# A change to a kernel

A Trainium2 kernel in Tile for eight cores. Each change is traced through the code before it is run; then its result is given, and at the end why.

## The reference

~~~python
import numpy as np
import jax
import jax.numpy as jnp
def _softmax(x, axis=-1):
    return jax.nn.softmax(x, axis=axis)
def _gelu(x):
    return jax.nn.gelu(x, approximate=True)
def _silu(x):
    return jax.nn.silu(x)
def _sigmoid(x):
    return jax.nn.sigmoid(x)
def _layernorm(x, axis=-1, eps=1e-05):
    m = jnp.mean(x, axis=axis, keepdims=True)
    v = jnp.var(x, axis=axis, keepdims=True)
    return (x - m) / jnp.sqrt(v + eps)
def _scatter_add(tgt, idx, src, axis=0):
    return tgt.at[idx].add(src)
def _segment_sum(src, seg, n):
    return jax.ops.segment_sum(src, seg, n)
kernel_name = 'mk_adj_preln_d2_adj_r2_700eb2'
def setup_float32(seed: int=0):
    np.random.seed(seed)
    _w = jnp.asarray
    def _rec_inputs():
        import jax
        import jax.numpy as jnp
        _gk = jax.random.key(0)
        x = -0.001003 + 1 * jax.random.normal(jax.random.fold_in(_gk, 1), (6144, 128), jnp.float32)
        _w = (1.0 + jnp.arange(6144, dtype=jnp.float32)) ** (-0.5)
        _w = _w / _w.mean()
        _pij = jnp.clip(0.000325521 * _w[:, None] * _w[None, :], 0.0, 1.0)
        _a = jax.random.uniform(jax.random.fold_in(_gk, 2), (6144, 6144)) < _pij
        _a = jnp.logical_or(_a, jnp.eye(6144, dtype=bool))
        _af = _a.astype(jnp.float32)
        _af = _af * jax.random.uniform(jax.random.fold_in(_gk, 3), (6144, 6144), jnp.float32, 0.05, 1)
        adj = _af
        return (x, adj)
    x, adj = _rec_inputs()
    def _L0_gnn_setup():
        import jax, jax.numpy as jnp
        import numpy as np
        TAU = 1.0
        EPS = 1e-10
        LN_EPS = 1e-05
        def _layernorm(x, g, b):
            m = jnp.mean(x, axis=-1, keepdims=True)
            v = jnp.mean((x - m) ** 2, axis=-1, keepdims=True)
            return (x - m) * jax.lax.rsqrt(v + LN_EPS) * g + b
        key = jax.random.key(0)
        N, D = (6144, 128)
        ks = jax.random.split(key, 12)
        s = 1.0 / np.sqrt(D)
        inp = {'x': jax.random.normal(ks[0], (N, D), jnp.float32), 'adj': jax.random.uniform(ks[1], (N, N), jnp.float32), 'u': jax.random.uniform(ks[2], (N, 2), jnp.float32), 'W1': jax.random.normal(ks[3], (D, D), jnp.float32) * s, 'b1': jnp.zeros((D,), jnp.float32), 'W2': jax.random.normal(ks[4], (D, D), jnp.float32) * s, 'b2': jnp.zeros((D,), jnp.float32), 'Wg': jax.random.normal(ks[5], (2 * D, D), jnp.float32) * s, 'bg': jnp.zeros((D,), jnp.float32), 'Wn': jax.random.normal(ks[6], (D, 2), jnp.float32) * s, 'bn': jnp.zeros((2,), jnp.float32), 'g_in': jnp.ones((D,), jnp.float32), 'b_in': jnp.zeros((D,), jnp.float32), 'g_out': jnp.ones((D,), jnp.float32), 'b_out': jnp.zeros((D,), jnp.float32)}
        return inp
    _L0_gnn_all = _L0_gnn_setup()
    _L0_gnn_in = {k: v for k, v in _L0_gnn_all.items() if k in ('u', 'W1', 'b1', 'W2', 'b2', 'Wg', 'bg', 'Wn', 'bn', 'g_in', 'b_in', 'g_out', 'b_out')}
    del _L0_gnn_all
    def _L1_gnn_setup():
        import jax, jax.numpy as jnp
        import numpy as np
        N, DIN, DOUT = (4096, 128, 128)
        NEG = -9000000000000000.0
        ALPHA = 0.2
        key = jax.random.key(0)
        kx, ka, kw, ks, kr = jax.random.split(key, 5)
        X = jax.random.normal(kx, (N, DIN), dtype=jnp.float32)
        A = (jax.random.uniform(ka, (N, N)) < 0.01).astype(jnp.float32)
        A = A.at[jnp.arange(N), jnp.arange(N)].set(1.0)
        lim_w = float(np.sqrt(6.0 / (DIN + DOUT)))
        W = jax.random.uniform(kw, (DOUT, DIN), jnp.float32, -lim_w, lim_w)
        b = jnp.zeros((DOUT,), jnp.float32)
        lim_a = float(np.sqrt(6.0 / (DOUT + 1)))
        a_s = jax.random.uniform(ks, (DOUT, 1), jnp.float32, -lim_a, lim_a)
        a_r = jax.random.uniform(kr, (DOUT, 1), jnp.float32, -lim_a, lim_a)
        return {'X': X, 'A': A, 'W': W, 'b': b, 'a_s': a_s, 'a_r': a_r}
    _L1_gnn_all = _L1_gnn_setup()
    _L1_gnn_in = {k: v for k, v in _L1_gnn_all.items() if k in ('W', 'b', 'a_s', 'a_r')}
    del _L1_gnn_all
    return {'x': x, 'adj': adj, 'L0_gnn_u': _L0_gnn_in['u'], 'L0_gnn_W1': _L0_gnn_in['W1'], 'L0_gnn_b1': _L0_gnn_in['b1'], 'L0_gnn_W2': _L0_gnn_in['W2'], 'L0_gnn_b2': _L0_gnn_in['b2'], 'L0_gnn_Wg': _L0_gnn_in['Wg'], 'L0_gnn_bg': _L0_gnn_in['bg'], 'L0_gnn_Wn': _L0_gnn_in['Wn'], 'L0_gnn_bn': _L0_gnn_in['bn'], 'L0_gnn_g_in': _L0_gnn_in['g_in'], 'L0_gnn_b_in': _L0_gnn_in['b_in'], 'L0_gnn_g_out': _L0_gnn_in['g_out'], 'L0_gnn_b_out': _L0_gnn_in['b_out'], 'L1_gnn_W': _L1_gnn_in['W'], 'L1_gnn_b': _L1_gnn_in['b'], 'L1_gnn_a_s': _L1_gnn_in['a_s'], 'L1_gnn_a_r': _L1_gnn_in['a_r']}
def reference_float32(x, adj, L0_gnn_u, L0_gnn_W1, L0_gnn_b1, L0_gnn_W2, L0_gnn_b2, L0_gnn_Wg, L0_gnn_bg, L0_gnn_Wn, L0_gnn_bn, L0_gnn_g_in, L0_gnn_b_in, L0_gnn_g_out, L0_gnn_b_out, L1_gnn_W, L1_gnn_b, L1_gnn_a_s, L1_gnn_a_r):
    import jax
    import jax.numpy as jnp
    def _L0_gnn_ref(x, adj, u, W1, b1, W2, b2, Wg, bg, Wn, bn, g_in, b_in, g_out, b_out):
        import jax, jax.numpy as jnp
        import numpy as np
        TAU = 1.0
        EPS = 1e-10
        LN_EPS = 1e-05
        def _layernorm(x, g, b):
            m = jnp.mean(x, axis=-1, keepdims=True)
            v = jnp.mean((x - m) ** 2, axis=-1, keepdims=True)
            return (x - m) * jax.lax.rsqrt(v + LN_EPS) * g + b
        residual = x
        x_norm = _layernorm(x, g_in, b_in)
        logits = x_norm @ Wn + bn
        gumbel = -jnp.log(-jnp.log(jnp.clip(u, EPS, 1.0)) + EPS)
        y_soft = jax.nn.softmax((logits + gumbel) / TAU, axis=-1)
        hard = jax.nn.one_hot(jnp.argmax(y_soft, axis=-1), 2, dtype=y_soft.dtype)
        y = hard + y_soft - jax.lax.stop_gradient(y_soft)
        gate = y[:, 1]
        sel_adj = adj * gate[:, None] * gate[None, :]
        view1 = x_norm
        view2 = sel_adj @ x_norm
        fusion_gate = jax.nn.sigmoid(jnp.concatenate([view1, view2], axis=-1) @ Wg + bg)
        fused = fusion_gate * (view1 @ W1 + b1) + (1.0 - fusion_gate) * (view2 @ W2 + b2)
        return _layernorm(fused + residual, g_out, b_out)
    def _L1_gnn_ref(X, A, W, b, a_s, a_r):
        import jax, jax.numpy as jnp
        import numpy as np
        N, DIN, DOUT = (4096, 128, 128)
        NEG = -9000000000000000.0
        ALPHA = 0.2
        H = X @ W.T + b
        s = H @ a_s
        r = H @ a_r
        e = jax.nn.leaky_relu(A * s + A * r.T, negative_slope=ALPHA)
        masked = jnp.where(A > 0, e, NEG)
        att = jax.nn.softmax(masked, axis=1)
        H_out = att @ H
        return H_out
    h = jnp.maximum(_layernorm(x, axis=-1), 0.0)
    x = x + _L0_gnn_ref(h, adj, L0_gnn_u, L0_gnn_W1, L0_gnn_b1, L0_gnn_W2, L0_gnn_b2, L0_gnn_Wg, L0_gnn_bg, L0_gnn_Wn, L0_gnn_bn, L0_gnn_g_in, L0_gnn_b_in, L0_gnn_g_out, L0_gnn_b_out)
    h = jnp.maximum(_layernorm(x, axis=-1), 0.0)
    x = x + _L1_gnn_ref(h, adj, L1_gnn_W, L1_gnn_b, L1_gnn_a_s, L1_gnn_a_r)
    return x
_drawn_inputs = setup_float32
def setup_float32(seed=0):
    import zlib
    import numpy as np
    out = dict(_drawn_inputs(seed))
    spreads = {'L0_gnn_b1': (0.0, 0.1),
     'L0_gnn_b2': (0.0, 0.1),
     'L0_gnn_bg': (0.0, 0.508),
     'L0_gnn_bn': (0.0, 0.1),
     'L0_gnn_g_in': (1.0, 0.2),
     'L0_gnn_b_in': (0.0, 0.1),
     'L0_gnn_g_out': (1.0, 0.2),
     'L0_gnn_b_out': (0.0, 0.1),
     'L1_gnn_b': (0.0, 0.1)}
    factors = {}
    for name, (base, spread) in spreads.items():
        noise = np.random.default_rng([zlib.crc32(name.encode()), seed]).standard_normal(out[name].shape)
        drawn = base * np.exp(spread * noise) if base else spread * noise
        out[name] = jnp.asarray(drawn.astype(out[name].dtype))
    for name, factor in factors.items():
        out[name] = (out[name] * factor).astype(out[name].dtype)
    return out
def setup_inputs():
    return {k: jnp.asarray(v).astype(jnp.bfloat16) for k, v in setup_float32(0).items()}
def reference(**inputs):
    out = reference_float32(**{k: v.astype(jnp.float32) for k, v in inputs.items()})
    return jax.tree.map(lambda v: v.astype(jnp.bfloat16), out)
~~~

## The kernel

This version passes the check below.

~~~python
import heapq
from concourse import mybir
import concourse.bass as bass
A = mybir.AluOpType
F = mybir.ActivationFunctionType
BF = mybir.dt.bfloat16
F32 = mybir.dt.float32
R8 = ("core_a", "core_b", "hbm")
NT = 6
NJ = 48
HW = 132
NA = 4
def input_shard_spec():
    return {"adj": (R8, None), "x": (R8, None), "L0_gnn_u": (R8, None)}
def row(ap):
    return ap.rearrange("(o d) -> o d", o=1)
def col(ap):
    return ap.rearrange("(d o) -> d o", o=1)
def kernel(tc, ins, outs):
    nc = tc.nc
    V, S, T, G, SP = nc.vector, nc.scalar, nc.tensor, nc.gpsimd, nc.sync
    adj, out = ins["adj"], outs[0]
    groups = [list(range(8))]
    with tc.sbuf_pool(name="const", bufs=1) as cp, tc.sbuf_pool(name="big", bufs=1) as big, \
            tc.sbuf_pool(name="ep", bufs=2) as ep, tc.sbuf_pool(name="l1", bufs=3) as l1:
        def kt(shape, dt, name):
            return cp.tile(shape, dt, name=name)
        AT = big.tile([128, NT, NJ, 128], BF, name="AT")
        NM = big.tile([128, NT, NJ, 128], BF, name="NM")
        zall = big.tile([128, 8 * NT * 128], BF, name="zall")
        zv = zall[:].rearrange("p (r t d) -> p r t d", r=8, t=NT)
        hall = [big.tile([128, 8, NA, HW], BF, name="hallA"), big.tile([128, 8, NT - NA, HW], BF, name="hallB")]
        hmine = kt([128, NT, HW], BF, "hmine")
        zmine = kt([128, NT, 128], BF, "zmine")
        scr = NM[:, 2:4, :, :].rearrange("p a j q -> p (a j q)")
        pos = [0]
        def sc(dims, dt):
            n = 1
            for d in dims:
                n *= d
            w = n * (2 if dt == F32 else 1)
            ap = scr[:, pos[0]:pos[0] + w]
            pos[0] += w
            assert pos[0] <= 2 * NJ * 128
            if dt == F32:
                ap = ap.bitcast(F32)
            if len(dims) == 2:
                ap = ap.rearrange("p (a b) -> p a b", a=dims[0])
            return ap
        xb = sc([NT, 128], BF)
        ub = kt([128, NT, 2], BF, "ub")
        gin = sc([128], BF)
        bin_ = sc([128], BF)
        wnb = sc([128, 2], BF)
        bnr = kt([128, 2], BF, "bnr")
        SP.dma_start(out=xb, in_=ins["x"][:, :].rearrange("(t p) d -> p t d", p=128))
        SP.dma_start(out=ub[:], in_=ins["L0_gnn_u"][:, :].rearrange("(t p) d -> p t d", p=128))
        SP.dma_start(out=wnb, in_=ins["L0_gnn_Wn"][:, :].partition_broadcast(128))
        SP.dma_start(out=gin, in_=ins["L0_gnn_g_in"][:].partition_broadcast(128))
        SP.dma_start(out=bin_, in_=ins["L0_gnn_b_in"][:].partition_broadcast(128))
        SP.dma_start(out=bnr[:], in_=ins["L0_gnn_bn"][:].partition_broadcast(128))
        w1 = sc([128], BF)
        SP.dma_start(out=w1, in_=ins["L0_gnn_W1"][:, :])
        an = [NM[:, 4, :, :], NM[:, 5, :, :]]
        SP.dma_start(out=an[0], in_=adj[0:128, :].rearrange("p (j q) -> p j q", q=128))
        w2 = sc([128], BF)
        wg = sc([2, 128], BF)
        wl = sc([128], BF)
        asr = kt([128, 2], BF, "asr")
        bl1 = kt([128, 1], BF, "bl1")
        brow = kt([1, 4, 128], BF, "brow")
        gout = kt([128, 128], BF, "gout")
        bout = sc([128], BF)
        for k, nm in enumerate(("L0_gnn_b1", "L0_gnn_bg", "L0_gnn_b2", "L1_gnn_b")):
            SP.dma_start(out=brow[:, k, :], in_=row(ins[nm][:]))
        SP.dma_start(out=w2, in_=ins["L0_gnn_W2"][:, :])
        SP.dma_start(out=wg, in_=ins["L0_gnn_Wg"][:, :].rearrange("(k p) d -> p k d", p=128))
        SP.dma_start(out=wl, in_=ins["L1_gnn_W"][:, :])
        SP.dma_start(out=an[1], in_=adj[128:256, :].rearrange("p (j q) -> p j q", q=128))
        SP.dma_start(out=asr[:, 0:1], in_=ins["L1_gnn_a_r"][:, :])
        SP.dma_start(out=asr[:, 1:2], in_=ins["L1_gnn_a_s"][:, :])
        SP.dma_start(out=bl1[:], in_=col(ins["L1_gnn_b"][:]))
        SP.dma_start(out=gout[:], in_=ins["L0_gnn_g_out"][:].partition_broadcast(128))
        SP.dma_start(out=bout, in_=ins["L0_gnn_b_out"][:].partition_broadcast(128))
        ident = kt([128, 128], BF, "ident")
        ones = kt([128, 128], BF, "ones")
        mhalf = kt([128, NT], F32, "mhalf")
        zrow = kt([1, 400], BF, "zrow")
        G.memset(mhalf[:], -0.5)
        G.memset(ident[:], 0.0)
        G.affine_select(out=ident[:], in_=ident[:], compare_op=A.not_equal, fill=1.0, base=0,
                        pattern=[[-1, 128]], channel_multiplier=1)
        G.memset(ones[:], 1.0)
        G.memset(zrow[:], 0.0)
        G.memset(hmine[:, :, 131:132], 0.0)
        pv_ = tc.psum_pool(name="pv", bufs=2)
        pv = pv_.__enter__()
        pe_ = tc.psum_pool(name="pe", bufs=2)
        pe = pe_.__enter__()
        ph_ = tc.psum_pool(name="ph", bufs=2)
        ph = ph_.__enter__()
        def rstd(dst, var_ap, n):
            V.tensor_scalar(out=dst, in0=var_ap, scalar1=1e-5, scalar2=None, op0=A.add)
            return G.tensor_tensor(out=dst, in0=dst, in1=mhalf[:, 0:n], op=A.pow)
        def stats(src, n, st, mv, rs):
            for t in range(n):
                V.bn_stats(out=st[:, t, :], in_=src[:, t, :])
            for t in range(n):
                V.bn_aggr(out=mv[:, t, :], in_=st[:, t, :])
            return rstd(rs, mv[:, 0:n, 1], n)
        def warm(n, pw=None):
            pw = pw or pe.tile([128, 384], F32, name="pq")
            for k in range(n):
                T.matmul(pw[:], lhsT=ones[:], rhs=ones[:, None, :].to_broadcast([128, 3, 128]), start=True, stop=True)
            return pw
        pw = warm(32)
        wk = lambda n, shape: kt([128] + shape, F32, n)
        uc = wk("uc", [NT, 2])
        gd = wk("gd", [NT])
        cb = wk("cb", [4])
        st1, mv1, rs1, nm1 = wk("st1", [NT, 6]), wk("mv1", [NT, 2]), wk("rs1", [NT]), wk("nm1", [NT])
        st2, mv2, rs2 = wk("st2", [NT, 6]), wk("mv2", [NT, 2]), wk("rs2", [NT])
        dot, gate = wk("dot", [NT]), wk("gate", [NT])
        gateb = kt([128, NT], BF, "gateb")
        h = sc([NT, 128], F32)
        hb = kt([128, NT, 128], BF, "hb")
        xn = sc([NT, 128], BF)
        wd = sc([128], F32)
        wdg = sc([128], F32)
        junk = sc([128], F32)
        V.tensor_scalar(out=uc[:], in0=ub[:], scalar1=1e-10, scalar2=1.0, op0=A.max, op1=A.min)
        S.activation(out=uc[:], in_=uc[:], func=F.Ln)
        V.tensor_scalar(out=uc[:], in0=uc[:], scalar1=-1.0, scalar2=1e-10, op0=A.mult, op1=A.add)
        S.activation(out=uc[:], in_=uc[:], func=F.Ln)
        hv = [slice(0, 3), slice(3, 6)]
        for s_ in hv:
            stats(xb[:, s_, :], 3, st1[:, s_, :], mv1[:, s_, :], rs1[:, s_])
        V.tensor_tensor(out=wd, in0=wnb[:, :, 1], in1=wnb[:, :, 0], op=A.subtract)
        V.scalar_tensor_tensor(out=wdg, in0=wd, scalar=1.0, in1=gin, op0=A.mult, op1=A.mult, accum_out=cb[:, 0:1])
        V.scalar_tensor_tensor(out=junk, in0=wd, scalar=1.0, in1=bin_, op0=A.mult, op1=A.mult, accum_out=cb[:, 1:2])
        for s_ in hv:
            V.scalar_tensor_tensor(out=nm1[:, s_], in0=mv1[:, s_, 0], scalar=-1.0, in1=rs1[:, s_], op0=A.mult, op1=A.mult)
            for t in range(s_.start, s_.stop):
                S.activation(out=h[:, t, :], in_=xb[:, t, :], func=F.Relu, scale=rs1[:, t:t + 1], bias=nm1[:, t:t + 1])
        V.tensor_tensor(out=gd[:], in0=uc[:, :, 1], in1=uc[:, :, 0], op=A.subtract)
        V.tensor_tensor(out=cb[:, 2:3], in0=bnr[:, 0:1], in1=bnr[:, 1:2], op=A.subtract)
        V.tensor_tensor(out=cb[:, 2:3], in0=cb[:, 2:3], in1=cb[:, 1:2], op=A.subtract)
        V.tensor_scalar(out=gd[:], in0=gd[:], scalar1=cb[:, 2:3], scalar2=None, op0=A.add)
        V.tensor_scalar(out=cb[:, 3:4], in0=cb[:, 0:1], scalar1=-1.0, scalar2=None, op0=A.mult)
        for s_ in hv:
            hold = stats(h[:, s_, :], 3, st2[:, s_, :], mv2[:, s_, :], rs2[:, s_])
            for t in range(s_.start, s_.stop):
                V.scalar_tensor_tensor(out=junk, in0=h[:, t, :], scalar=1.0, in1=wdg, op0=A.mult, op1=A.mult,
                                       accum_out=dot[:, t:t + 1])
            V.scalar_tensor_tensor(out=dot[:, s_], in0=mv2[:, s_, 0], scalar=cb[:, 3:4], in1=dot[:, s_],
                                   op0=A.mult, op1=A.add)
        for s_ in hv:
            V.tensor_tensor(out=dot[:, s_], in0=dot[:, s_], in1=rs2[:, s_], op=A.mult)
            V.tensor_tensor(out=gate[:, s_], in0=dot[:, s_], in1=gd[:, s_], op=A.is_gt)
            for t in range(s_.start, s_.stop):
                V.tensor_scalar(out=xn[:, t, :], in0=h[:, t, :], scalar1=mv2[:, t, 0:1], scalar2=rs2[:, t:t + 1],
                                op0=A.subtract, op1=A.mult)
            V.tensor_tensor(out=xn[:, s_, :], in0=xn[:, s_, :], in1=gin[:, None, :].to_broadcast([128, 3, 128]), op=A.mult)
            V.tensor_tensor(out=xn[:, s_, :], in0=xn[:, s_, :], in1=bin_[:, None, :].to_broadcast([128, 3, 128]), op=A.add)
            for t in range(s_.start, s_.stop):
                V.tensor_scalar(out=zmine[:, t, :], in0=xn[:, t, :], scalar1=gate[:, t:t + 1], scalar2=None, op0=A.mult)
        tc.hold_ready_signals(groups, hold.ins)
        with tc.collective(replica_groups=groups, shared_outs=[zall[:]], sems=1) as cc:
            inc = cc.remote_dma_broadcast_einops(zv, zmine[:], remote_sem=cc.sems[0],
                                                 repeat="R p t d -> S p R t d")
            cc.wait_inc(cc.sems[0], inc, acquire=[zall[:]])
        for it in range(2, NT):
            SP.dma_start_transpose(out=AT[:, it, :, :], in_=adj[it * 128:(it + 1) * 128, :])
        rhs1 = kt([128, 3, 128], BF, "rhs1")
        rhs2 = kt([128, 3, 128], BF, "rhs2")
        rb = kt([1, 3, 128], BF, "rb")
        wcat = kt([128, 130], BF, "wcat")
        wsb = kt([128, 128], BF, "wsb")
        bcat = kt([1, 130], BF, "bcat")
        sb0 = kt([128, 1], F32, "sb0")
        xnT = kt([128, NT, 128], BF, "xnT")
        gbc = kt([128, NT, 128], BF, "gbc")
        x1 = kt([128, NT, 128], F32, "x1")
        for k, c1, c2 in ((0, 0.5, -0.5), (2, 0.5, 0.5)):
            S.activation(out=rhs1[:, k, :], in_=w1, func=F.Copy, scale=c1)
            S.activation(out=rhs2[:, k, :], in_=w2, func=F.Copy, scale=c2)
        S.copy(out=rhs1[:, 1, :], in_=wg[:, 0, :])
        S.copy(out=rhs2[:, 1, :], in_=wg[:, 1, :])
        G.tensor_tensor(out=x1[:], in0=xb, in1=bout[:, None, :].to_broadcast([128, NT, 128]), op=A.add)
        G.tensor_tensor(out=rb[:, 0, :], in0=brow[:, 0, :], in1=brow[:, 2, :], op=A.subtract)
        G.tensor_scalar(out=rb[:, 0, :], in0=rb[:, 0, :], scalar1=0.5, scalar2=None, op0=A.mult)
        G.tensor_copy(out=rb[:, 1, :], in_=brow[:, 1, :])
        G.tensor_tensor(out=rb[:, 2, :], in0=brow[:, 0, :], in1=brow[:, 2, :], op=A.add)
        G.tensor_scalar(out=rb[:, 2, :], in0=rb[:, 2, :], scalar1=0.5, scalar2=None, op0=A.mult)
        G.memset(wcat[:, 128:129], 0.0)
        G.memset(bcat[:, 128:129], 1.0)
        G.tensor_copy(out=bcat[:, 0:128], in_=brow[:, 3, :])
        S.copy(out=hb[:], in_=h)
        V.tensor_copy(out=gateb[:], in_=gate[:])
        with tc.psum_pool(name="ptr", bufs=2) as ptr:
            def nat(it):
                for b in range(6):
                    pt = ptr.tile([128, 8, 128], BF, name="ptr")
                    for k in range(8):
                        T.transpose(pt[:, k, :], an[it][:, b * 8 + k, :], ident[:])
                    warm(2, pw)
                    if it == 0 or b % 2:
                        S.copy(out=AT[:, it, b * 8:b * 8 + 8, :], in_=pt[:])
                    else:
                        V.tensor_copy(out=AT[:, it, b * 8:b * 8 + 8, :], in_=pt[:])
            nat(0)
            pt = ptr.tile([128, 8, 128], BF, name="ptr")
            for t in range(NT):
                T.transpose(pt[:, t, :], xn[:, t, :], ident[:])
            T.transpose(pt[:, 6, :], wl, ident[:])
            V.tensor_copy(out=xnT[:], in_=pt[:, 0:NT, :])
            V.tensor_copy(out=wcat[:, 0:128], in_=pt[:, 6, :])
            nat(1)
            for half in range(2):
                pg = pe.tile([128, 384], F32, name="pq")
                for t in range(3):
                    T.matmul(pg[:, t * 128:(t + 1) * 128], lhsT=gateb[:, 3 * half + t:3 * half + t + 1].to_broadcast([128, 128]),
                             rhs=ident[:], start=True, stop=True)
                S.copy(out=gbc[:, 3 * half:3 * half + 3, :], in_=pg[:])
            pa = pe.tile([128, 384], F32, name="pq")
            T.matmul(pa[:, 0:2], lhsT=wl, rhs=asr[:], start=True, stop=True)
            T.matmul(pa[:, 2:3], lhsT=bl1[:].to_broadcast([128, 128]), rhs=asr[:, 1:2], start=True, stop=True)
            T.matmul(pa[0:1, 4:5], lhsT=bl1[:], rhs=asr[:, 0:1], start=True, stop=True)
            S.copy(out=wcat[:, 129:130], in_=pa[:, 0:1])
            S.copy(out=wsb[:], in_=pa[:, 1:2].to_broadcast([128, 128]))
            S.copy(out=sb0[:], in_=pa[:, 2:3])
            S.copy(out=bcat[:, 129:130], in_=pa[0:1, 4:5])
        pacc_ = tc.psum_pool(name="pacc", bufs=1)
        pacc = pacc_.__enter__()
        sbc = kt([128, NT, 128], BF, "sbc")
        s025 = kt([128, NT, 128], BF, "s025")
        stf, mvf, rsf = wk("stf", [NT, 6]), wk("mvf", [NT, 2]), wk("rsf", [NT])
        stg, mvg, rsg = wk("stg", [NT, 6]), wk("mvg", [NT, 2]), wk("rsg", [NT])
        def negmask(it):
            for q in range(6):
                js = slice(8 * q, 8 * q + 8)
                V.tensor_scalar(out=NM[:, it, js, :], in0=AT[:, it, js, :], scalar1=0.0, scalar2=-1.0, op0=A.is_gt, op1=A.add)
                yield 0.55
        def layer0(t):
            v2 = pv.tile([128, 128], F32, name="v2")
            pq = pe.tile([128, 384], F32, name="pq")
            T.matmul(pq[:], lhsT=ones[0:1, :], rhs=rb[:], start=True, stop=False)
            T.matmul(pq[:, 256:384], lhsT=ident[:], rhs=hb[:, t, :], start=False, stop=False)
            T.matmul(pq[:], lhsT=xnT[:, t, :], rhs=rhs1[:], start=False, stop=False)
            for j in range(NJ):
                T.matmul(v2[:], lhsT=zv[:, j // NT, j % NT, :], rhs=AT[:, t, j, :], start=(j == 0), stop=(j == NJ - 1))
                if j % 8 == 7:
                    yield 0.53
            v2b = ep.tile([128, 128], BF, name="v2b")
            th = ep.tile([128, 128], F32, name="th")
            f = ep.tile([128, 128], F32, name="f")
            y = ep.tile([128, 128], F32, name="y")
            h1 = ep.tile([128, 128], BF, name="h1")
            h1T = ep.tile([128, 128], BF, name="h1T")
            V.tensor_tensor(out=v2b[:], in0=v2[:], in1=gbc[:, t, :], op=A.mult)
            yield 0.35
            T.matmul(pq[:], lhsT=v2b[:], rhs=rhs2[:], start=False, stop=True)
            yield 0.4
            S.activation(out=th[:], in_=pq[:, 128:256], func=F.Tanh, scale=0.5)
            yield 0.35
            V.tensor_tensor(out=f[:], in0=th[:], in1=pq[:, 0:128], op=A.mult)
            yield 0.33
            V.tensor_tensor(out=f[:], in0=f[:], in1=pq[:, 256:384], op=A.add)
            yield 0.33
            V.bn_stats(out=stf[:, t, :], in_=f[:])
            yield 0.33
            V.bn_aggr(out=mvf[:, t, :], in_=stf[:, t, :])
            yield 0.2
            rstd(rsf[:, t:t + 1], mvf[:, t:t + 1, 1], 1)
            V.scalar_tensor_tensor(out=y[:], in0=f[:], scalar=mvf[:, t, 0:1], in1=gout[:], op0=A.subtract, op1=A.mult)
            yield 0.85
            V.scalar_tensor_tensor(out=x1[:, t, :], in0=y[:], scalar=rsf[:, t:t + 1], in1=x1[:, t, :], op0=A.mult, op1=A.add)
            yield 0.33
            V.bn_stats(out=stg[:, t, :], in_=x1[:, t, :])
            yield 0.33
            V.bn_aggr(out=mvg[:, t, :], in_=stg[:, t, :])
            yield 0.2
            pows.append(rstd(rsg[:, t:t + 1], mvg[:, t:t + 1, 1], 1))
            yield 0.85
            V.tensor_scalar(out=h1[:], in0=x1[:, t, :], scalar1=mvg[:, t, 0:1], scalar2=rsg[:, t:t + 1], op0=A.subtract, op1=A.mult)
            yield 0.4
            p = ph.tile([128, 512], F32, name="ph")
            hT = p[:, 448:512].bitcast(BF)
            T.transpose(hT, h1[:], ident[:])
            yield 0.3
            V.tensor_scalar(out=h1T[:], in0=hT, scalar1=0.0, scalar2=None, op0=A.max)
            yield 0.3
            T.matmul(p[:, 0:130], lhsT=ones[0:1, :], rhs=bcat[:], start=True, stop=False)
            T.matmul(p[:, 0:130], lhsT=h1T[:], rhs=wcat[:], start=False, stop=True)
            T.matmul(p[:, 256:384], lhsT=wsb[:], rhs=h1T[:], start=True, stop=True)
            yield 0.5
            S.copy(out=hmine[:, t, 0:130], in_=p[:, 0:130])
            S.activation(out=sbc[:, t, :], in_=p[:, 256:384], func=F.Identity, bias=sb0[:])
            yield 0.35
            V.tensor_tensor(out=hmine[:, t, 130:131], in0=p[:, 129:130], in1=hmine[:, t, 129:130], op=A.subtract)
            yield 0.25
            V.tensor_scalar(out=s025[:, t, :], in0=sbc[:, t, :], scalar1=0.25, scalar2=None, op0=A.mult)
        pows = []
        def exchange(dst, src):
            with tc.collective(replica_groups=groups, shared_outs=[dst], sems=1) as cc:
                inc = cc.remote_dma_broadcast_einops(dst, src, remote_sem=cc.sems[0], repeat="R p t d -> S p R t d")
                cc.wait_inc(cc.sems[0], inc, acquire=[dst])
        rneg = [kt([128, 8, NA], F32, "rnegA"), kt([128, 8, NT - NA], F32, "rnegB")]
        rpos = [kt([128, 8, NA], F32, "rposA"), kt([128, 8, NT - NA], F32, "rposB")]
        def rvec(g):
            V.tensor_tensor(out=rpos[g][:], in0=hall[g][:, :, :, 129], in1=hall[g][:, :, :, 130], op=A.add)
            V.tensor_scalar(out=rneg[g][:], in0=rpos[g][:], scalar1=-1.0, scalar2=None, op0=A.mult)
            V.tensor_scalar(out=rpos[g][:], in0=rpos[g][:], scalar1=1.25, scalar2=None, op0=A.mult)
        acc = [pacc.tile([128, 3, 129], F32, name="acc%d" % g) for g in range(2)]
        for g in range(2):
            T.matmul(acc[g][:], lhsT=zrow[:, 0:128], rhs=zrow[:, 0:387], start=True, stop=False, skip_group_check=True)
        class Chunk:
            def __init__(self, n, jts, i0, ni, pc):
                self.jts, self.i0, self.ni, self.w, self.pc, self.nj = jts, i0, ni, ni * 128, pc, len(jts)
                self.m = zall[:, (n % 6) * 1024:(n % 6) * 1024 + 1024]
                self.sl = slice(i0, i0 + ni)
                self.m4 = self.m.rearrange("p (b a q) -> p b a q", a=ni, b=self.nj)
                self.m3 = self.m.rearrange("p (b c) -> p b c", b=self.nj)
            def jcol(self, k):
                g, r, t = self.jts[k]
                return r * NT + NA * g + t
            def scores(self):
                for k, (g, r, t) in enumerate(self.jts):
                    V.tensor_scalar(out=self.m4[:, k], in0=sbc[:, self.sl, :], scalar1=rneg[g][:, r, t:t + 1],
                                    scalar2=rpos[g][:, r, t:t + 1], op0=A.max, op1=A.add)
            def add(self):
                sv = s025[:, self.sl, :].rearrange("p a q -> p (a q)")
                for eng, lo, hi in ((G, 0, self.pc), (V, self.pc, self.w)):
                    eng.tensor_tensor(out=self.m3[:, :, lo:hi], in0=self.m3[:, :, lo:hi],
                                      in1=sv[:, None, lo:hi].to_broadcast([128, self.nj, hi - lo]), op=A.add)
            def mult(self):
                k = 0
                while k < self.nj:
                    e = k + 1
                    while e < self.nj and self.jcol(e) == self.jcol(e - 1) + 1:
                        e += 1
                    j0 = self.jcol(k)
                    V.tensor_tensor(out=self.m4[:, k:e], in0=self.m4[:, k:e],
                                    in1=AT[:, self.sl, j0:j0 + e - k, :].rearrange("p a b q -> p b a q"), op=A.mult)
                    k = e
            def expo(self):
                self.p = l1.tile([128, 1024], BF, name="p", bufs=4)
                S.activation(out=self.p[:], in_=self.m, func=F.Exp, scale=0.8)
            def pe(self, last):
                p4 = self.p[:].rearrange("p (b a q) -> p b a q", a=self.ni, b=self.nj)
                for k, (g, r, t0) in enumerate(self.jts):
                    rhs = hall[g][:, r, t0, 0:129]
                    for a in range(self.ni):
                        t = self.i0 + a
                        T.matmul(acc[t // 3][:, t % 3, :], lhsT=NM[:, t, self.jcol(k), :], rhs=rhs, start=False,
                                 stop=False, skip_group_check=True)
                        T.matmul(acc[t // 3][:, t % 3, :], lhsT=p4[:, k, a, :], rhs=rhs, start=False,
                                 stop=last and k == self.nj - 1, skip_group_check=True)
        omine = zmine
        rd = wk("rd", [NT])
        def finish(i0, ni):
            for t in range(i0, i0 + ni):
                V.reciprocal(out=rd[:, t:t + 1], in_=acc[t // 3][:, t % 3, 128:129])
                V.scalar_tensor_tensor(out=omine[:, t, :], in0=acc[t // 3][:, t % 3, 0:128], scalar=rd[:, t:t + 1],
                                       in1=x1[:, t, :], op0=A.mult, op1=A.add)
        def send(i0, ni, dst):
            ov = dst.rearrange("p (r t d) -> p r t d", r=8, t=ni)
            exchange(ov, omine[:, i0:i0 + ni, :])
            orow = out[:, :].rearrange("(r t p) d -> p r t d", r=8, p=128)
            for t in range(ni):
                SP.dma_start(out=orow[:, :, i0 + t, :], in_=ov[:, :, t, :])
        specs = [([(0, r, t0), (0, r, t0 + 1)], 0, NA, 352) for r in range(8) for t0 in (0, 2)]
        specs += [([(1, r, 0), (1, r, 1)], 0, NA, 352) for r in range(8)]
        n1 = len(specs)
        specs += [([(0, r, t) for t in range(4)], NA, 2, 216) for r in range(8)]
        specs += [([(1, r + e, t) for e in range(2) for t in range(2)], NA, 2, 216) for r in range(0, 8, 2)]
        n2 = len(specs)
        LAG = 2
        heap = []
        def at(time, gen):
            heapq.heappush(heap, (time, len(heap) + order[0], gen))
            order[0] += 100
        order = [0]
        def once(fn, *args):
            def g():
                fn(*args)
                return
                yield
            return g()
        def exchange_a():
            exchange(hall[0][:], hmine[:, 0:NA, :])
        chunks = []
        def attention():
            for s_ in range(n2 + LAG):
                if s_ < n2:
                    chunks.append(Chunk(s_, *specs[s_]))
                    chunks[s_].scores()
                    yield 0.4
                    chunks[s_].add()
                    yield 0.3
                c_ = s_ - LAG
                if c_ >= 0:
                    chunks[c_].mult()
                    yield 0.3
                    chunks[c_].expo()
                    chunks[c_].pe(c_ in (n1 - 1, n2 - 1))
                    yield 0.5
                if c_ == n1 + 1:
                    finish(0, NA)
                if c_ == n1 + 3:
                    send(0, NA, NM[:, 0, 0:8 * NA, :].rearrange("p a b -> p (a b)"))
            finish(NA, 2)
            send(NA, 2, NM[:, 1, 0:8 * 2, :].rearrange("p a b -> p (a b)"))
        def warming(n, k):
            pw = pe.tile([128, 384], F32, name="pq")
            for _ in range(n):
                warm(k, pw)
                yield 0.5
        def slow(gen, skip, factor):
            for k, dt in enumerate(gen):
                yield dt if k < skip else dt * factor
        for t, start in enumerate((30.5, 33.7, 37.3, 43.4, 48.9, 54.5)):
            at(start, slow(layer0(t), 6, (1.3, 1.12, 1.12, 1.0, 1.12, 1.9)[t]))
        for t, start, f in ((0, 25.5, 1.0), (1, 30.5, 1.0), (2, 37.5, 1.6), (3, 43.4, 1.0), (4, 54.0, 1.0), (5, 58.0, 1.3)):
            at(start, slow(negmask(t), 0, f))
        for start, n, k in ((41.2, 3, 3), (47.2, 3, 3), (52.6, 3, 3), (57.8, 9, 3)):
            at(start, warming(n, k))
        at(54.0, once(exchange_a))
        at(58.5, once(rvec, 0))
        at(58.6, attention())
        at(72.0, once(exchange, hall[1][:], hmine[:, NA:NT, :]))
        at(80.0, once(rvec, 1))
        with tc.manual_schedule():
            while heap:
                time, o, gen = heapq.heappop(heap)
                try:
                    dt = next(gen)
                    heapq.heappush(heap, (time + dt, o, gen))
                except StopIteration:
                    pass
        for c in (pacc_, ph_, pe_, pv_):
            c.__exit__(None, None, None)
~~~

## The check

Each version is built for the chip and then run in the instruction-level simulator with its race detector on. The run must end, and the outputs must be finite and agree with the reference within bounds. A version can fail by a data race, a semaphore race, a deadlock, NaN or inf, wrong values, a read of memory that it has not written, or a refusal by the build. The simulator fills memory that was never written with NaN and refuses most reads of bytes that still belong to an earlier tile. Tile gives a tile its slot at its first write; tiles of one tag take their slots in the order in which the code first writes them, while other ready work may be reordered; a deadlock over slots is found when the kernel is built. The race detector takes semaphore waits and drains, with what follows from them, as order. Queue order serves between TensorE's matmuls and transposes, except in the row-tile case below; on another engine it does not order a compute instruction's write after an earlier compute instruction's read, whatever the distance. It also counts as data races, when nothing orders them, two engines on one PSUM bank and 32-partition quadrant, reads included; two matmuls from different row tiles of one tiling mode into one bank and quadrant; and two Pool instructions in which different Q7 cores both read or both write the same 16 partitions, the cores being counted from each operand's start partition. A wait on an engine's compute instruction covers its earlier compute instructions. Most reads of SBUF or PSUM bytes last written under another tensor's name are refused, padding included.

## Change 1, to the kernel above

~~~diff
--- before.py
+++ after.py
@@ -93,12 +93,14 @@
         G.memset(ones[:], 1.0)
         G.memset(zrow[:], 0.0)
         G.memset(hmine[:, :, 131:132], 0.0)
-        pv_ = tc.psum_pool(name="pv", bufs=2)
+        pv_ = tc.psum_pool(name="pv", bufs=1)
         pv = pv_.__enter__()
         pe_ = tc.psum_pool(name="pe", bufs=2)
         pe = pe_.__enter__()
-        ph_ = tc.psum_pool(name="ph", bufs=2)
+        ph_ = tc.psum_pool(name="ph", bufs=1)
         ph = ph_.__enter__()
+        pn_ = tc.psum_pool(name="pn", bufs=1)
+        pn = pn_.__enter__()
         def rstd(dst, var_ap, n):
             V.tensor_scalar(out=dst, in0=var_ap, scalar1=1e-5, scalar2=None, op0=A.add)
             return G.tensor_tensor(out=dst, in0=dst, in1=mhalf[:, 0:n], op=A.pow)
@@ -169,7 +171,7 @@
             inc = cc.remote_dma_broadcast_einops(zv, zmine[:], remote_sem=cc.sems[0],
                                                  repeat="R p t d -> S p R t d")
             cc.wait_inc(cc.sems[0], inc, acquire=[zall[:]])
-        for it in range(2, NT):
+        for it in range(2, NT - 1):
             SP.dma_start_transpose(out=AT[:, it, :, :], in_=adj[it * 128:(it + 1) * 128, :])
         rhs1 = kt([128, 3, 128], BF, "rhs1")
         rhs2 = kt([128, 3, 128], BF, "rhs2")
@@ -182,10 +184,10 @@
         gbc = kt([128, NT, 128], BF, "gbc")
         x1 = kt([128, NT, 128], F32, "x1")
         for k, c1, c2 in ((0, 0.5, -0.5), (2, 0.5, 0.5)):
-            S.activation(out=rhs1[:, k, :], in_=w1, func=F.Copy, scale=c1)
-            S.activation(out=rhs2[:, k, :], in_=w2, func=F.Copy, scale=c2)
-        S.copy(out=rhs1[:, 1, :], in_=wg[:, 0, :])
-        S.copy(out=rhs2[:, 1, :], in_=wg[:, 1, :])
+            G.tensor_scalar(out=rhs1[:, k, :], in0=w1, scalar1=c1, scalar2=None, op0=A.mult)
+            G.tensor_scalar(out=rhs2[:, k, :], in0=w2, scalar1=c2, scalar2=None, op0=A.mult)
+        G.tensor_copy(out=rhs1[:, 1, :], in_=wg[:, 0, :])
+        G.tensor_copy(out=rhs2[:, 1, :], in_=wg[:, 1, :])
         G.tensor_tensor(out=x1[:], in0=xb, in1=bout[:, None, :].to_broadcast([128, NT, 128]), op=A.add)
         G.tensor_tensor(out=rb[:, 0, :], in0=brow[:, 0, :], in1=brow[:, 2, :], op=A.subtract)
         G.tensor_scalar(out=rb[:, 0, :], in0=rb[:, 0, :], scalar1=0.5, scalar2=None, op0=A.mult)
@@ -203,8 +205,7 @@
                     pt = ptr.tile([128, 8, 128], BF, name="ptr")
                     for k in range(8):
                         T.transpose(pt[:, k, :], an[it][:, b * 8 + k, :], ident[:])
-                    warm(2, pw)
-                    if it == 0 or b % 2:
+                    if it == 0 and b < 4 or b % 2:
                         S.copy(out=AT[:, it, b * 8:b * 8 + 8, :], in_=pt[:])
                     else:
                         V.tensor_copy(out=AT[:, it, b * 8:b * 8 + 8, :], in_=pt[:])
@@ -216,6 +217,7 @@
             V.tensor_copy(out=xnT[:], in_=pt[:, 0:NT, :])
             V.tensor_copy(out=wcat[:, 0:128], in_=pt[:, 6, :])
             nat(1)
+            SP.dma_start(out=an[1], in_=adj[640:768, :].rearrange("p (j q) -> p j q", q=128))
             for half in range(2):
                 pg = pe.tile([128, 384], F32, name="pq")
                 for t in range(3):
@@ -241,14 +243,33 @@
                 js = slice(8 * q, 8 * q + 8)
                 V.tensor_scalar(out=NM[:, it, js, :], in0=AT[:, it, js, :], scalar1=0.0, scalar2=-1.0, op0=A.is_gt, op1=A.add)
                 yield 0.55
+        vt = pv.tile([128, 4, 128], F32, name="vt")
+        pt5 = pn.tile([128, 2, 4, 128], BF, name="pt5")
+        pneg = pn.tile([128, 128], F32, name="pneg")
+        n_det = 3 * NJ
+        det = [0]
+        def nat5():
+            for b in range(12):
+                for k in range(4):
+                    T.transpose(pt5[:, b % 2, k, :], an[1][:, b * 4 + k, :], ident[:])
+                S.copy(out=AT[:, 5, b * 4:b * 4 + 4, :], in_=pt5[:, b % 2])
+                yield 0.5
+        def detect(pieces, n=8):
+            for _ in range(pieces):
+                for _ in range(n):
+                    k = det[0]
+                    det[0] += 1
+                    T.matmul(pneg[:], lhsT=NM[:, k // NJ, k % NJ, :], rhs=AT[:, k // NJ, k % NJ, :], start=(k == 0),
+                             stop=(k == n_det - 1))
+                yield 0.53
         def layer0(t):
-            v2 = pv.tile([128, 128], F32, name="v2")
+            v2 = vt[:, t % 2, :]
             pq = pe.tile([128, 384], F32, name="pq")
             T.matmul(pq[:], lhsT=ones[0:1, :], rhs=rb[:], start=True, stop=False)
             T.matmul(pq[:, 256:384], lhsT=ident[:], rhs=hb[:, t, :], start=False, stop=False)
             T.matmul(pq[:], lhsT=xnT[:, t, :], rhs=rhs1[:], start=False, stop=False)
             for j in range(NJ):
-                T.matmul(v2[:], lhsT=zv[:, j // NT, j % NT, :], rhs=AT[:, t, j, :], start=(j == 0), stop=(j == NJ - 1))
+                T.matmul(v2, lhsT=zv[:, j // NT, j % NT, :], rhs=AT[:, t, j, :], start=(j == 0), stop=(j == NJ - 1))
                 if j % 8 == 7:
                     yield 0.53
             v2b = ep.tile([128, 128], BF, name="v2b")
@@ -257,7 +278,7 @@
             y = ep.tile([128, 128], F32, name="y")
             h1 = ep.tile([128, 128], BF, name="h1")
             h1T = ep.tile([128, 128], BF, name="h1T")
-            V.tensor_tensor(out=v2b[:], in0=v2[:], in1=gbc[:, t, :], op=A.mult)
+            V.tensor_tensor(out=v2b[:], in0=v2, in1=gbc[:, t, :], op=A.mult)
             yield 0.35
             T.matmul(pq[:], lhsT=v2b[:], rhs=rhs2[:], start=False, stop=True)
             yield 0.4
@@ -300,6 +321,8 @@
             V.tensor_tensor(out=hmine[:, t, 130:131], in0=p[:, 129:130], in1=hmine[:, t, 129:130], op=A.subtract)
             yield 0.25
             V.tensor_scalar(out=s025[:, t, :], in0=sbc[:, t, :], scalar1=0.25, scalar2=None, op0=A.mult)
+            done.append(t)
+        done = []
         pows = []
         def exchange(dst, src):
             with tc.collective(replica_groups=groups, shared_outs=[dst], sems=1) as cc:
@@ -356,19 +379,83 @@
                                  stop=False, skip_group_check=True)
                         T.matmul(acc[t // 3][:, t % 3, :], lhsT=p4[:, k, a, :], rhs=rhs, start=False,
                                  stop=last and k == self.nj - 1, skip_group_check=True)
-        omine = zmine
-        rd = wk("rd", [NT])
-        def finish(i0, ni):
-            for t in range(i0, i0 + ni):
+        om = lambda t: zmine[:, t, :] if t < NA else hmine[:, t, 0:128]
+        rd, okd = wk("rd", [NT]), wk("okd", [NT])
+        negs = wk("negs", [40])
+        bad = wk("bad", [4])
+        D_LO, D_HI = 0.04, 1e30
+        def finish(ts):
+            for t in ts:
                 V.reciprocal(out=rd[:, t:t + 1], in_=acc[t // 3][:, t % 3, 128:129])
-                V.scalar_tensor_tensor(out=omine[:, t, :], in0=acc[t // 3][:, t % 3, 0:128], scalar=rd[:, t:t + 1],
+                V.scalar_tensor_tensor(out=om(t), in0=acc[t // 3][:, t % 3, 0:128], scalar=rd[:, t:t + 1],
                                        in1=x1[:, t, :], op0=A.mult, op1=A.add)
-        def send(i0, ni, dst):
-            ov = dst.rearrange("p (r t d) -> p r t d", r=8, t=ni)
-            exchange(ov, omine[:, i0:i0 + ni, :])
+        def check_rows(t0, t1):
+            for a, b in ((t0, min(t1, 3)), (max(t0, 3), t1)):
+                if a < b:
+                    D = acc[a // 3][:, a % 3:a % 3 + b - a, 128]
+                    V.tensor_scalar(out=okd[:, a:b], in0=D, scalar1=D_HI, scalar2=None, op0=A.is_le)
+                    V.scalar_tensor_tensor(out=okd[:, a:b], in0=D, scalar=D_LO, in1=okd[:, a:b], op0=A.is_ge, op1=A.mult)
+        def send(g):
+            i0, ni, w, src = ((0, NA, 128, zmine[:, 0:NA, :]), (NA, NT - NA, HW, hmine[:, NA:NT, :]))[g]
+            ov = NM[:, g, :, :].rearrange("p a b -> p (a b)")[:, 0:8 * ni * w].rearrange("p (r t d) -> p r t d", r=8, t=ni)
+            exchange(ov, src)
             orow = out[:, :].rearrange("(r t p) d -> p r t d", r=8, p=128)
             for t in range(ni):
-                SP.dma_start(out=orow[:, :, i0 + t, :], in_=ov[:, :, t, :])
+                SP.dma_start(out=orow[:, :, i0 + t, :], in_=ov[:, :, t, 0:128])
+            return ov
+        def negscan(k):
+            t, j = 3 + k // 12, (k % 12) * 4
+            S.activation(out=vt[:], in_=AT[:, t, j:j + 4, :], func=F.Relu, scale=-1.0, accum_out=negs[:, k:k + 1])
+        def neg_flag():
+            V.scalar_tensor_tensor(out=vt[:, 0, :], in0=pneg[:], scalar=1.0, in1=ident[:], op0=A.mult, op1=A.mult,
+                                   accum_out=negs[:, 36:37])
+            V.tensor_reduce(out=bad[:, 0:1], in_=negs[:, 0:37], axis=mybir.AxisListType.X, op=A.add)
+            V.tensor_scalar(out=bad[:, 0:1], in0=bad[:, 0:1], scalar1=0.0, scalar2=None, op0=A.is_gt)
+            V.tensor_scalar(out=bad[:, 0:1], in0=bad[:, 0:1], scalar1=-1.0, scalar2=None, op0=A.mult)
+        def row_flag():
+            V.tensor_reduce(out=bad[:, 1:2], in_=okd[:], axis=mybir.AxisListType.X, op=A.add)
+            V.tensor_scalar(out=hmine[:, NA:NT, 128], in0=bad[:, 1:2].to_broadcast([128, 2]), scalar1=bad[:, 0:1],
+                            scalar2=float(NT), op0=A.add, op1=A.not_equal)
+        def fallback():
+            flat = lambda ap: ap.rearrange("p a j q -> p (a j q)")
+            X = flat(NM[:, 2:4]).bitcast(F32).rearrange("p (j q) -> p j q", q=128)
+            tmp = flat(NM[:, 4:5]).bitcast(F32)
+            U = tmp[:, 0:1024].rearrange("p (j q) -> p j q", q=128)
+            M1 = tmp[:, 1024:2048].rearrange("p (j q) -> p j q", q=128)
+            rall = tmp[:, 2048:2096]
+            mx = tmp[:, 2112:2240]
+            mrow = tmp[:, 2240:2241]
+            mxb = tmp[:, 2304:2368].bitcast(BF)
+            dg = tmp[:, 2368:2432].bitcast(BF)
+            pb = NM[:, 5]
+            rv = rall.rearrange("p (r t) -> p r t", t=NT)
+            for g, sl in ((0, slice(0, NA)), (1, slice(NA, NT))):
+                V.tensor_scalar(out=rv[:, :, sl], in0=rneg[g][:], scalar1=-1.0, scalar2=None, op0=A.mult)
+            pm, pT = fps[:, 0:128], fps[:, 256:320].bitcast(BF)
+            for t in range(NT):
+                for q in range(6):
+                    js = slice(8 * q, 8 * q + 8)
+                    V.tensor_tensor(out=U, in0=sbc[:, t, None, :].to_broadcast([128, 8, 128]),
+                                    in1=rall[:, js, None].to_broadcast([128, 8, 128]), op=A.add)
+                    V.scalar_tensor_tensor(out=U, in0=U, scalar=0.2, in1=U, op0=A.mult, op1=A.max)
+                    V.tensor_tensor(out=U, in0=U, in1=AT[:, t, js, :], op=A.mult)
+                    V.tensor_scalar(out=M1, in0=AT[:, t, js, :], scalar1=0.0, scalar2=-1.0, op0=A.is_gt, op1=A.add)
+                    V.scalar_tensor_tensor(out=U, in0=M1, scalar=1.0, in1=U, op0=A.add, op1=A.mult)
+                    V.scalar_tensor_tensor(out=X[:, js, :], in0=M1, scalar=9e15, in1=U, op0=A.mult, op1=A.add)
+                V.tensor_reduce(out=mx, in_=X.rearrange("p j q -> p q j"), axis=mybir.AxisListType.X, op=A.max)
+                V.tensor_copy(out=mxb, in_=mx)
+                T.transpose(pT, mxb, ident[:])
+                V.tensor_reduce(out=mrow, in_=pT, axis=mybir.AxisListType.X, op=A.max)
+                V.tensor_scalar(out=dg, in0=ident[:], scalar1=mrow, scalar2=None, op0=A.mult)
+                T.matmul(pm, lhsT=ones[:], rhs=dg, start=True, stop=True)
+                V.tensor_tensor(out=X, in0=X, in1=pm[:, None, :].to_broadcast([128, NJ, 128]), op=A.subtract)
+                S.activation(out=pb, in_=X, func=F.Exp)
+                for j in range(NJ):
+                    r, tt = j // NT, j % NT
+                    rhs = hall[0][:, r, tt, 0:129] if tt < NA else hall[1][:, r, tt - NA, 0:129]
+                    T.matmul(acc[t // 3][:, t % 3, :], lhsT=pb[:, j, :], rhs=rhs, start=(j == 0), stop=(j == NJ - 1),
+                             skip_group_check=True)
+                finish([t])
         specs = [([(0, r, t0), (0, r, t0 + 1)], 0, NA, 352) for r in range(8) for t0 in (0, 2)]
         specs += [([(1, r, 0), (1, r, 1)], 0, NA, 352) for r in range(8)]
         n1 = len(specs)
@@ -381,14 +468,6 @@
             heapq.heappush(heap, (time, len(heap) + order[0], gen))
             order[0] += 100
         order = [0]
-        def once(fn, *args):
-            def g():
-                fn(*args)
-                return
-                yield
-            return g()
-        def exchange_a():
-            exchange(hall[0][:], hmine[:, 0:NA, :])
         chunks = []
         def attention():
             for s_ in range(n2 + LAG):
@@ -403,33 +482,39 @@
                     chunks[c_].mult()
                     yield 0.3
                     chunks[c_].expo()
+                    for k in range(6 * (c_ - 6) // 5, 6 * (c_ - 5) // 5):
+                        negscan(k) if k >= 0 else None
                     chunks[c_].pe(c_ in (n1 - 1, n2 - 1))
                     yield 0.5
                 if c_ == n1 + 1:
-                    finish(0, NA)
-                if c_ == n1 + 3:
-                    send(0, NA, NM[:, 0, 0:8 * NA, :].rearrange("p a b -> p (a b)"))
-            finish(NA, 2)
-            send(NA, 2, NM[:, 1, 0:8 * 2, :].rearrange("p a b -> p (a b)"))
-        def warming(n, k):
-            pw = pe.tile([128, 384], F32, name="pq")
-            for _ in range(n):
-                warm(k, pw)
-                yield 0.5
+                    finish(range(0, NA))
+                    check_rows(0, NA)
+                if c_ == n1 + 4:
+                    send(0)
+            neg_flag()
+            finish(range(NA, NT))
+            check_rows(NA, NT)
+            row_flag()
         def slow(gen, skip, factor):
             for k, dt in enumerate(gen):
                 yield dt if k < skip else dt * factor
-        for t, start in enumerate((30.5, 33.7, 37.3, 43.4, 48.9, 54.5)):
-            at(start, slow(layer0(t), 6, (1.3, 1.12, 1.12, 1.0, 1.12, 1.9)[t]))
-        for t, start, f in ((0, 25.5, 1.0), (1, 30.5, 1.0), (2, 37.5, 1.6), (3, 43.4, 1.0), (4, 54.0, 1.0), (5, 58.0, 1.3)):
+        for t, start, f in ((0, 30.0, 1.0), (1, 33.3, 1.0), (2, 36.7, 1.0), (3, 42.0, 1.0), (4, 47.5, 1.0), (5, 56.0, 1.3)):
+            at(start, slow(layer0(t), 6, f))
+        for t, start, f in ((0, 31.0, 1.0), (1, 36.5, 1.0), (2, 41.0, 1.0), (3, 46.5, 1.0), (4, 66.0, 4.0), (5, 80.0, 4.0)):
             at(start, slow(negmask(t), 0, f))
-        for start, n, k in ((41.2, 3, 3), (47.2, 3, 3), (52.6, 3, 3), (57.8, 9, 3)):
-            at(start, warming(n, k))
-        at(54.0, once(exchange_a))
-        at(58.5, once(rvec, 0))
-        at(58.6, attention())
-        at(72.0, once(exchange, hall[1][:], hmine[:, NA:NT, :]))
-        at(80.0, once(rvec, 1))
+        for start, n in ((40.2, 3), (45.3, 4), (50.9, 3)):
+            at(start, detect(n))
+        at(60.0, slow(detect(16, 4), 0, 3.2))
+        at(52.8, nat5())
+        def exch(g):
+            while len(done) < (NA, NT)[g]:
+                yield 0.1
+            exchange(hall[g][:], hmine[:, (0, NA)[g]:(NA, NT)[g], :])
+            yield (3.4, 9.0)[g]
+            rvec(g)
+        at(50.0, exch(0))
+        at(56.5, attention())
+        at(60.0, exch(1))
         with tc.manual_schedule():
             while heap:
                 time, o, gen = heapq.heappop(heap)
@@ -438,5 +523,19 @@
                     heapq.heappush(heap, (time + dt, o, gen))
                 except StopIteration:
                     pass
-        for c in (pacc_, ph_, pe_, pv_):
+            assert det[0] == n_det, det
+            ovb = send(1)
+            fps = ph.tile([128, 512], F32, name="ph")
+            flg = kt([128, 8], BF, "flg")
+            flag = kt([1, 1], mybir.dt.int32, "flag")
+            V.tensor_copy(out=flg[:], in_=ovb[:, :, 0, 128])
+            T.matmul(fps[0:1, 400:408], lhsT=ones[:, 0:1], rhs=flg[:], start=True, stop=True)
+            V.tensor_reduce(out=bad[0:1, 2:3], in_=fps[0:1, 400:408], axis=mybir.AxisListType.X, op=A.max)
+            V.tensor_scalar(out=flag[:], in0=bad[0:1, 2:3], scalar1=0.0, scalar2=None, op0=A.is_gt)
+        redo = nc.values_load(flag[0:1, 0:1], min_val=0, max_val=1)
+        with tc.If(redo > 0):
+            fallback()
+            send(0)
+            send(1)
+        for c in (pacc_, pn_, ph_, pe_, pv_):
             c.__exit__(None, None, None)
~~~

### Trace

1. Hunks, in order.
 - Pools: `pv` and `ph` go from 2 bufs to 1; new `pn` with bufs=1.
 - DMA transposes cover AT rows 2..4 only.
 - rhs1/rhs2 are built on Pool instead of ScalarE.
 - `nat` loses its warm-up matmuls and shifts two copies to V.
 - `an[1]` (NM[:,5]) is reloaded with adj rows 640..767.
 - New `vt`, `pt5`, `pneg`, `nat5`, `detect`; `v2` becomes `vt[:, t % 2, :]`.
 - `done` list; `om` sends t≥4 through hmine; `check_rows`, `negscan`, `neg_flag`, `row_flag`, `fallback`.
 - `send(g)` uses width 132 for g=1; new timetable; `exch`.
 - Tail: flag, `values_load`, `tc.If`.

2. PSUM space. While ptr is open: pv 1 + pe 2 + ph 1 + pn 2 (tags pt5, pneg) + ptr 2 = 8. Later pacc's two 1548-byte tiles replace ptr: 8 again. vt is 4·128·4 = 2048 bytes, pt5 is 2·4·128·2 = 2048 bytes, one bank each. It fits.

3. SBUF. AT and NM 147456, zall 12288, hall 12672, const about 21000, ep 4608, l1 8192: about 206 KB against about 212,800 bytes. New tiles (okd, negs, bad, flg, flag) add a few hundred bytes, so more than 5 KiB remains.

4. Two accumulation groups in vt's bank: does a `start` clear another open group's bits? The Trainium skill's PSUM page says first_mm clears the whole bank on the written quadrants. Groups issue at t=0: 30.0 to 32.65, its read of v2 at 33.18; t=1: 33.3 to 35.95, read 36.48; t=2: 36.7, read 39.88; t=3: 42.0; t=4: 47.5; t=5: 56.0 to 58.65, read 59.18. Each read is issued before the next start, and TensorE issues in that order. PE against V in one bank of one tensor is serialised by Tile. No overlap exists.

5. nat5 against layer0(5). nat5 writes AT[:,5, 4b..4b+3] at 52.8+0.5b: b=0 at 52.8, b=11 at 58.3. layer0(5) reads j 0..7 at 56.0 (b=1 at 53.3), j 32..39 at 58.12 (b=9 at 57.3), j 40..47 at 58.65 (b=11 at 58.3). The `slow` skip of 6 keeps these yields unscaled. Every write is issued first, the last by 0.35. Its source an[1] is loaded after nat(1)'s reads, under the name NM, and negmask(5) overwrites it only at 80.

6. zall reuse. Attention now starts at 56.5 while layer0(5) is reading zv. Chunk 0 writes columns 0..1023, j 0..7, at 56.5; these were read at 56.0. Chunk 1 (j 8..15) at 57.2, read 56.53. Chunk 2 (j 16..23) at 57.9, read 57.06. Chunk 3 at 59.4, read 57.59; chunk 5 at 62.4, read 58.65. The reads come first, and the write-after-read wait is Tile's.

7. rneg and hall before attention. layer0(3) takes 3.18+6.95, so done at 52.13; layer0(4) ends at 57.63, so the first four entries are t=0..3. exch(0) sends at about 52.2, rvec(0) at 55.6, before 56.5. layer0(5) ends near 56+3.18+9.04 = 68.2; exch(1) then, rvec(1) at about 77.3. The first g=1 scores, s_=16, come at 57.9+14·1.5 = 78.9. That margin also holds.

8. Masks. NM[:,2:4] overlays scr; negmask(2) starts at 41.0, after all scr readers were issued, and it is the same tensor. negmask(4) ends at 77, negmask(5) at 91, first needed by c_=24 near 95.

9. detect counts: 24+32+24+64 = 144 = n_det, so the assert holds. k=48 (NM[:,1], made 36.5..39.3) runs after 45.3; k≥96 runs after 60. pneg has its own bank, one start and one stop. For nonnegative adj each diagonal product is zero, hence negs[:,36] is zero.

10. negscan: c_=6 gives k 0..0, c_=35 gives 34..35; contiguous 0..35, so negs 0..36 are all written before `tensor_reduce`. It overwrites vt from about 67.9, after the last v2 read at 59.18. ScalarE fp32 output to PSUM is legal; `neg_flag` has one PSUM input, pneg.

11. ph with one buffer: p lives 38.43..39.88, 41.73..43.2, 45.13..46.6, 50.43..51.9, 55.93..57.4, then about 66.0; no two overlap, and fps comes last. pq: at most two live (t=1 to 37.9, t=2 from 36.7). No slot cycle appears.

12. om/hmine: hmine[:,4:6] was sent at 68.2 and is rewritten at the end, near 111. Does anything guard the broadcast's source read? It is an operand of a traced instruction, the same dependence that lets zmine be reused. Column 128 is set by row_flag after finish writes 0..127; columns 129..131 were written earlier. send(1) places 8·2·132 = 2112 of 6144 columns in NM[:,1], last read by PE at c_=23 and by detect at about 77.

13. check_rows: (0,3),(3,4), then (4,6); okd is fully written. A clean row sums to 6, plus 0, so `not_equal` 6 gives 0. Flags of all ranks arrive through ovb on every core, so every core takes the same branch and collectives inside the If stay matched.

14. Fallback operands, since they must build: X is 12288 bf16 as 6144 fp32 = 48·128; tmp 3072 fp32, highest slice 2432; pT is 64 fp32 words as 128 bf16; matmul operands are bf16, transposes keep dtype. Each acc group starts and stops before the next. If a row's D were below 0.04, this path still forms the masked softmax of the reference.

15. Pool work: `G.tensor_scalar` and copies read SBUF scr and write SBUF, all from partition 0, so cores keep their own partitions. rhs1/rhs2 are complete in program order before layer0.

16. How the builder treats a collective inside `tc.If` and `values_load` is not printed; nothing shown forbids it. The riskiest accesses are the zall overwrite from 56.5 and the shared vt bank; the first is closed by the read order of step 6, the second by starts spaced past each v2 read. The forecast is a pass, with the runtime branch as the leftover doubt.

Verdict before the run: it passes the check (chance of passing: 77 in 100).

### Result

The version passed the check.

## Why change 1 passed

A near version gave wrong values:

~~~text
AssertionError: relative error 8.433738e-02 > 2e-2
assert 0.08433737922171969 < 0.02
~~~

From that version to this one:

~~~diff
--- before.py
+++ after.py
@@ -483,5 +483,6 @@
                     yield 0.3
                     chunks[c_].expo()
-                    negscan(c_)
+                    for k in range(6 * (c_ - 6) // 5, 6 * (c_ - 5) // 5):
+                        negscan(k) if k >= 0 else None
                     chunks[c_].pe(c_ in (n1 - 1, n2 - 1))
                     yield 0.5
~~~

The fragile place is `vt`. Change 1 makes it both the accumulator of `layer0`, through `vt[:, t % 2, :]`, and the scratch output of `negscan`, which writes all of `vt[:]`. In the printed schedule `layer0(5)` issues its last matmuls into `v2` at 58.65 and reads `v2` at 59.18.

The near version's `negscan(c_)` puts the first scan at `c_` = 0. That is `s_` = 2, which starts at 57.9 and reaches `expo` at 58.9, between those two points. The scan writes `Relu` of -AT, which is zero for this nonnegative `adj`. `v2b` for tile 5 is then zero: `view2` is lost on one row tile of six on each core. Tile orders the accesses to `vt` as the code issues them, so there is no race and no NaN, only finite wrong numbers. That fits the message `relative error 8.433738e-02 > 2e-2`. The message names no line, but the printed pair is the only difference between the two versions, and both issue the same 36 scans, only at different times.

In the passing version `range(6 * (c_ - 6) // 5, 6 * (c_ - 5) // 5)` with `if k >= 0` gives no scan until `c_` = 6, at 67.9, well after 59.18. It still makes all 36 scans, ending with 34 and 35 at `c_` = 35. The deciding rule comes from the code: the order in which it writes and reads the shared tile.

On a chip. No chip run of this version is shown, and a pass in the simulator leaves that open.

The trace in hindsight. Step 10 decided it: it puts the first `negscan` write at "about 67.9, after the last v2 read at 59.18", and both times recount.

Step 12 has two false numbers. Of NM[:,1] it says last read "by detect at about 77"; those blocks are k 48..95, and k 92..95 is issued at 60 + 3 · 1.696, about 65.1. It says hmine[:,4:6] "was sent at 68.2"; `layer0(5)` ends at 68.215, so the 0.1 poll sends at 68.3. Step 1 says that `nat` "shifts two copies to V"; under `it == 0 and b < 4 or b % 2` only one moves, `it` = 0 with `b` = 4, since `b` = 5 is odd and stays on ScalarE. None of these moves the verdict.

Step 12's guard on the broadcast source and step 16's collective inside `tc.If` rested on unprinted behaviour of the builder. The result settles that the build accepts the branch; nothing printed says whether the fallback arm ran, so its values stay unsettled.

To carry over. When a scan or reduction borrows an accumulator's PSUM tile as scratch under a hand-timed schedule, compute when its first write is issued and compare that with the last consumer's read, not with the last matmul: Tile keeps the order given, even if it destroys a value still needed.
